# A change to a kernel

A Trainium2 kernel in raw Bass. Each change is traced through the code before it is run; then its result is given, and at the end why.

## The inputs

The reference program's inputs, by name, type and shape:

~~~text
x: float32 [16, 100, 128]
ctx_768: float32 [16, 1444, 96]
L0_attn_wq: float32 [128, 128]
L0_attn_wk: float32 [128, 128]
L0_attn_wv: float32 [128, 128]
L0_xattn_Wq: float32 [128, 1024]
L0_xattn_Wk: float32 [96, 1024]
L0_xattn_Wv: float32 [96, 1024]
L0_xattn_Wo: float32 [1024, 128]
L0_xattn_bo: float32 [128]
L0_ffn_ternary_weight: int32 [128, 128]
L0_ffn_bias: float32 [128]
L0_ffn_act_scale: float32 []
~~~

## The kernel

This version passes the check below. Parts that the changes do not touch are left out, as marked.

~~~python
# ... lines 1 to 8 stand in the diff
    NK, DC = ctx_in.shape[1:]
    DH, H, _ = wqT_in.shape
    T = B * S
    P = nc.NUM_PARTITIONS
    Q = H * S
# ... lines 14 to 19 stand in the diff
    STEPS = NP * NCH
    LAG = 2
    RING = 3
    QT = -(-Q // P)
    PIECES = 3
    PW = 482
    PAT = [0, PW, NK - PW]
    QB = H // 4
    PARTS = 4
    EPS = 1e-5
    MAGIC = 1.5 * 2.0 ** 23
    QMAX = 127.0
# ... lines 32 to 37 stand in the diff
        def two(name, shape, dt=F32):
            return [sb(f"{name}{i}", shape, dt) for i in range(2)]
        def sem(name):
            return stack.enter_context(nc.semaphore(name))
        X = sb("X", [S, B, D])
        M = sb("M", [D, H, DC])
        G = sb("G", [DC, H, D])
        wqT = sb("wqT", [DH, H, D])
        wkT = sb("wkT", [DH, H, DC])
        wvT = sb("wvT", [DH, H, DC])
        wo = sb("wo", [DH, H, D])
        ident = sb("ident", [P, P])
        wself = sb("wself", [D, 5, D])
# ... lines 51 to 60 left out
        q_hi = two("q_hi", [DC + 1, Q], F32R)
        q_lo = two("q_lo", [DC, Q], F32R)
# ... lines 63 to 70 stand in the diff
        pr_lo = sb("pr_lo", [P, RING, PAIR], F32R)
        maxes = sb("maxes", [P, QT, PIECES])
        negmax = sb("negmax", [P, QT])
        negmaxT = sb("negmaxT", [QT, P], F32R)
        sums = sb("sums", [H, S])
        rsums = sb("rsums", [H, S])
        o_sb = sb("o_sb", [DC + 1, Q])
        rrow = sb("rrow", [1, Q])
        rball = sb("rball", [DC, Q])
        st1, st2, st3 = (sb(f"st{i}", [S, 6]) for i in (1, 2, 3))
        mv1, mv2, mv3 = (sb(f"mv{i}", [S, 2]) for i in (1, 2, 3))
        ve1, ve2, ve3 = (sb(f"ve{i}", [S, 1]) for i in (1, 2, 3))
        rs1, rs2, rs3 = (sb(f"rs{i}", [S, 1]) for i in (1, 2, 3))
# ... lines 84 to 87 left out
        qk = two("qk", [D, 2, S])
        V = two("V", [S, D])
        sc = two("sc", [S, S])
        nsmax = two("nsmax", [S, 1])
        ssum = two("ssum", [S, 1])
        rsum = two("rsum", [S, 1])
        prT = two("prT", [S, S])
        x1 = two("x1", [S, D])
        xn2 = two("xn2", [S, D])
        x2T = two("x2T", [D, S])
        x2 = sb("x2", [S, D])
# ... lines 99 to 102 left out
        result = two("result", [S, D])
        banks = stack.enter_context(nc.psum_tensor("banks", [P, 8, 512], F32))
# ... lines 105 to 111 stand in the diff
        rrow_in_s = sem("rrow_in_s")
        out_s = sem("out_s")
        const_s = sem("const_s")
        mg_ready = sem("mg_ready")
        st_ready = sem("st_ready")
        pv_done = sem("pv_done")
        misc_ready = sem("misc_ready")
        max0_ready = sem("max0_ready")
        m_done, g_done = sem("m_done"), sem("g_done")
        exp_done, hi_done = sem("exp_done"), sem("hi_done")
        o_evac = sem("o_evac")
        qhi_done = sem("qhi_done")
        cThi_done, cNhi_done = sem("cThi_done"), sem("cNhi_done")
        sexp_done = sem("sexp_done")
        vchain = sem("vchain")
# ... lines 127 to 132 stand in the diff
        xn1_done, xn2_done, xd_done = sem("xn1_done"), sem("xn2_done"), sem("xd_done")
        wffn_done = sem("wffn_done")
        pchain = sem("pchain")
        cTlo_done, cNlo_done, on_done = sem("cTlo_done"), sem("cNlo_done"), sem("on_done")
        rstd_done = [sem(f"rstd{i}_done") for i in (1, 2, 3)]
        x1b_done, x2b_done = sem("x1b_done"), sem("x2b_done")
        def at_least(eng, s, value):
            if not isinstance(value, int) or value > 0:
# ... lines 141 to 148 stand in the diff
        for what, s in zip(SELF[:-1], (3, 4, 5, 6, 9, 10)):
            AT[s].append((what, 0, 2))
        k = 0
# ... lines 152 to 157 left out
        for what, s in (("T3", 19), ("F", 21)):
            AT[s].append((what, 0, -1))
        LATE = ("q", "y")
        for j in range(QB):
            AT[(0, 2, 5, 8)[j]].append(("q", j, 1))
        AT[12].append(("y", 0, -1))
        AT[15].append(("T2", 0, 2))
        def present(b, away):
            return not isinstance(b, int) or 0 <= b + away < B
        def length(b):
            return sum(present(b, away) for items in AT.values() for _, _, away in items)
        FULLBODY = sum(len(items) for items in AT.values())
        assert FULLBODY % 2 == 0
        def base(b):
            if isinstance(b, int):
                return NSTART + sum(length(i) for i in range(b))
            return NSTART + length(0) - FULLBODY + b * FULLBODY
# ... lines 175 to 186 left out
        def batches(eng, body):
            body(0, 0)
            with eng.Fori(0, LOOPED // 2) as i:
                for h in (0, 1):
# ... lines 191 to 196 stand in the diff
            def __init__(self, eng, s, each):
                self.eng, self.s, self.each = eng, s, each
# ... lines 199 to 218 left out
            def wait(self):
                self.eng.wait_ge(self.s, self.base + self.at)
# ... lines 221 to 250 stand in the diff
                sp.dma_start(q_hi[par][DC:DC + 1, 0:full * P].bitcast(F32),
                             negmaxT[0:full, :].bitcast(F32)).then_inc(row_in_s, 16)
                sp.dma_start(q_hi[par][DC:DC + 1, full * P:Q].bitcast(F32),
                             negmaxT[full:QT, P - (Q - full * P):P].bitcast(F32)).then_inc(row_in_s, 16)
            def move_sums(n):
                sp.wait_ge(o_evac, NP * (n + 1))
                sp.dma_start(sums[:, :], o_sb[DC:DC + 1, :].rearrange("p (h s) -> p h s", h=H)).then_inc(sums_in_s, 16)
                sp.wait_ge(recip_done, n + 1)
                sp.dma_start(rrow[:, :].rearrange("p (h s) -> p h s", h=H), rsums[:, :]).then_inc(rrow_in_s, 16)
            def store(n, par, use):
                sp.wait_ge(misc_free, use + 1)
                sp.dma_start(out[n, :, :], result[par][:, :]).then_inc(out_s, 16)
# ... lines 263 to 265 left out
            def body(b, par):
# ... lines 267 to 273 left out
                if present(b, -1):
                    store(before, 1 - par, use_of(b, "F"))
                if present(b, 1):
                    move_negmax(b + 1, 1 - par, use_of(b, "negmax"))
            batches(sp, body)
# ... lines 279 to 285 stand in the diff
            nc.gpsimd.memset(mask[:, :], 0.0).then_inc(pchain, 1)
            pool.wait_ge(pchain, 2)
# ... lines 288 to 294 left out
            pool.wait_ge(const_s, 4)
            def constant(view, value):
                nc.gpsimd.memset(view.bitcast(F32), value).then_inc(const_s, 1)
# ... lines 298 to 310 stand in the diff
            def power(i, n, ve, mv, rs):
                pool.wait_ge(stats_done[i], n + 1)
                order.link(nc.gpsimd.tensor_tensor(out=ve[:, :], in0=mv[:, 1:2], in1=eps[:, :], op=ALU.add))
                nc.gpsimd.tensor_tensor(out=rs[:, :], in0=ve[:, :], in1=minus_half[:, :],
                                        op=ALU.pow).then_inc(rstd_done[i], 1)
            def residual(n, par):
                nc.gpsimd.tensor_tensor(out=X[:, bass.ds(n, 1), :].rearrange("p a d -> p (a d)"), in0=x1[par][:, :], in1=bo_bc[:, :],
                                        op=ALU.add).then_inc(x1b_done, 1)
# ... lines 319 to 337 stand in the diff
                order.link(nc.gpsimd.partition_broadcast(rball[:, :], rrow[:, :]))
                nc.gpsimd.tensor_tensor(out=o_sb[0:DC, :], in0=o_sb[0:DC, :], in1=rball[:, :],
                                        op=ALU.mult).then_inc(on_done, 1)
            def ffn_input(n):
                power(2, n, ve3, mv3, rs3)
                nc.gpsimd.tensor_tensor(out=x2b[:, :], in0=x2[:, :], in1=fb_bc[:, :], op=ALU.add).then_inc(x2b_done, 1)
# ... lines 344 to 355 stand in the diff
                if present(b, 2):
                    power(0, b + 2, ve1, mv1, rs1)
# ... lines 358 to 363 left out
                if present(b, 2):
                    power(1, b + 2, ve2, mv2, rs2)
                    residual(b + 2, par)
                if present(b, -1):
                    ffn_input(b - 1)
            batches(pool, body)
            order.enter(B)
            normalize(B - 1)
            ffn_input(B - 1)
        @block.scalar
        def _(act):
            def self_exp(n, par):
                act.wait_ge(smax_done, n + 1)
                nc.scalar.activation(sc[par][:, :], sc[par][:, :], ACT.Exp, bias=nsmax[par][:, :],
                                     accum_out=ssum[par][:, :]).then_inc(sexp_done, 1)
            def high_N(n, par, part):
                if part == 0:
                    act.wait_ge(ctx_in_s, (n + 1) * 48)
                    at_least(act, pv_done, (n - 1) * STEPS)
                if part < PARTS - 1:
# ... lines 384 to 391 stand in the diff
                                     ACT.Copy).then_inc(qhi_done, 1)
            def evacuate(n, pair, y_use=None):
                act.wait_ge(pv_done, n * STEPS + (pair + 1) * NCH)
                if y_use is not None:
                    act.wait_ge(misc_ready, y_use + 1)
                nc.scalar.activation(o_sb[:, pair * PAIR:(pair + 1) * PAIR].rearrange("p (a q) -> p a q", a=2),
                                     banks[0:DC + 1, OUT:OUT + 2, 0:BLK], ACT.Copy).then_inc(o_evac, 1)
# ... lines 399 to 422 stand in the diff
                for s in range(STEPS):
                    n = b * STEPS + s
                    pair = banks[:, ST + 2 * (s % 2):ST + 2 * (s % 2) + 2, 0:BLK]
# ... lines 426 to 446 left out
        def _(dve):
# ... lines 448 to 450 left out
            def stats(st, x):
                order.mark(nc.vector.bn_stats(st[:, :], x))
            def aggregate(i, st, mv):
                nc.vector.bn_aggr(mv[:, :], st[:, :]).then_inc(stats_done[i], 1)
            def normalized(i, n, dst, x, mv, rs, done):
                dve.wait_ge(rstd_done[i], n + 1)
                return nc.vector.tensor_scalar(dst, x, mv[:, 0:1], rs[:, :], ALU.subtract, ALU.mult).then_inc(done, 1)
            def row(n):
                return X[:, bass.ds(n, 1), :].rearrange("p a d -> p (a d)")
            def consume(n, par, what, j, use, bank):
# ... lines 461 to 509 left out
                elif what == "T2":
                    nc.vector.tensor_copy(x2T[par][:, :], here[:, 0:S]).then_inc(misc_free, 1)
                elif what == "y":
                    dve.wait_ge(x1b_done, n + 1)
                    nc.vector.tensor_tensor(x2[:, :], here[0:S, 0:D], row(n), ALU.add).then_inc(misc_free, 1)
                    dve.wait_ge(misc_free, use + 1)
                    stats(st3, x2[:, :])
                elif what == "T3":
                    nc.vector.tensor_copy(xdT[:, :], here[:, 0:S]).then_inc(misc_free, 1)
                elif what == "F":
                    dve.wait_ge(x2b_done, n + 1)
                    at_least(dve, out_s, n * 16)
                    nc.vector.tensor_tensor(result[par][:, :], here[0:S, 0:D], x2b[:, :], ALU.add).then_inc(misc_free, 1)
            def quantize(part):
                if part == 0:
                    order.wait()
                    link(nc.vector.tensor_scalar(xneg[:, :], xq[:, :], scl[:, 3:4], 0.0, ALU.mult, ALU.min))
                    link(nc.vector.tensor_scalar(xq[:, :], xq[:, :], scl[:, 3:4], 0.0, ALU.mult, ALU.max))
                elif part == 1:
                    link(nc.vector.scalar_tensor_tensor(out=xq[:, :], in0=xq[:, :], scalar=QMAX, in1=xneg[:, :],
                                                        op0=ALU.min, op1=ALU.add))
                    link(nc.vector.tensor_scalar(xq[:, :], xq[:, :], -QMAX, MAGIC, ALU.max, ALU.add))
                else:
                    nc.vector.tensor_scalar(xq[:, :], xq[:, :], MAGIC, scl[:, 2:3], ALU.subtract,
                                            ALU.mult).then_inc(xd_done, 1)
            def high_T(n, par, half):
# ... lines 536 to 549 stand in the diff
                    dve.wait_ge(rstd_done[0], 1)
                    dve.wait_ge(xn1_done, 1)
                stats(st1, X[:, n, :])
                order.wait()
                aggregate(0, st1, mv1)
# ... lines 555 to 593 stand in the diff
                for s in range(STEPS):
                    n = b * STEPS + s
# ... lines 596 to 606 left out
                    if present(b, -1):
                        if s == 15:
                            normalize3(b - 1)
                        if 16 <= s <= 18:
                            quantize(s - 16)
                    for what, j, away, use, bank in at[s]:
                        if what not in LATE:
                            consume(b + away, par if away == 2 else 1 - par, what, j, use, bank)
                    y_before = s > 0 and "y" in [what for what, *_ in at[s - 1]]
                    if s == 0 or "AO" in whats or y_before:
                        order.wait()
# ... lines 618 to 625 stand in the diff
                        aggregate(1, st2, mv2)
                    if y_before:
                        aggregate(2, st3, mv3)
                    if s == 3 and present(b, -1):
                        dve.wait_ge(sums_in_s, b * 16)
                        nc.vector.reciprocal(rsums[:, :], sums[:, :]).then_inc(recip_done, 1)
                    for what, j, away, use, bank in at[s]:
                        if what in LATE:
                            consume(b + away, par if away == 2 else 1 - par, what, j, use, bank)
            batches(dve, body)
            order.enter(B)
            dve.wait_ge(sums_in_s, B * 16)
            nc.vector.reciprocal(rsums[:, :], sums[:, :]).then_inc(recip_done, 1)
            consume(B - 1, 1, "y", 0, base(B), MISC + base(B) % 2)
            order.wait()
            aggregate(2, st3, mv3)
            normalize3(B - 1)
            for part in range(3):
                quantize(part)
            consume(B - 1, 1, "T3", 0, base(B) + 1, MISC + (base(B) + 1) % 2)
            consume(B - 1, 1, "F", 0, base(B) + 2, MISC + (base(B) + 2) % 2)
        @block.tensor
        def _(pe):
            def fill(n, par, what, j, use, bank):
                at_least(pe, misc_free, use - 1)
                here = banks[:, bank, :]
                if what == "q":
                    for i in range(4):
                        h = 4 * j + i
                        mm = nc.tensor.matmul(here[0:DC, i * S:(i + 1) * S], M[:, h, :], x2T[par][:, :],
                                              start=True, stop=True)
# ... lines 657 to 687 left out
                elif what == "T2":
                    pe.wait_ge(xn2_done, n + 1)
                    mm = nc.tensor.transpose(here[:, 0:S], xn2[par][:, :], ident[0:S, 0:S])
                elif what == "y":
                    pe.wait_ge(on_done, n + 1)
                    for h in range(H):
                        mm = nc.tensor.matmul(here[0:S, 0:D], o_sb[0:DC, h * S:(h + 1) * S], G[:, h, :],
                                              start=(h == 0), stop=(h == H - 1))
                elif what == "T3":
# ... lines 697 to 756 stand in the diff
                if i == 0:
                    at_least(pe, hi_done, b * STEPS + s - 1)
                keys = slice(c * P, (c + 1) * P)
# ... lines 760 to 763 left out
                for a in range(2):
                    q0 = pair * PAIR + a * BLK
                    mm = nc.tensor.matmul(banks[:, ST + 2 * (s % 2) + a, 0:BLK], k, q[:, q0:q0 + BLK],
                                          start=(i == 0), stop=(i == 2))
# ... lines 768 to 779 stand in the diff
                    pe.wait_ge(lo_done, b * STEPS + s + 1)
                r = s % RING
                terms = [(cN_hi[par][:, c, 0:DC + 1], pr_hi, DC + 1), (cN_lo[par][:, c, :], pr_hi, DC),
                         (cN_hi[par][:, c, 0:DC + 1], pr_lo, DC + 1)]
# ... lines 784 to 795 stand in the diff
                        elif s >= LAG:
# ... lines 797 to 803 stand in the diff
                for i in range(3):
                    values(B - 1, 1, s, i)
            for k, what in enumerate(("y", "T3", "F")):
                fill(B - 1, 1, what, 0, base(B) + k, MISC + (base(B) + k) % 2)
def kernel(x, ctx_768, L0_attn_wq, L0_attn_wk, L0_attn_wv, L0_xattn_Wq, L0_xattn_Wk, L0_xattn_Wv,
           L0_xattn_Wo, L0_xattn_bo, L0_ffn_ternary_weight, L0_ffn_bias, L0_ffn_act_scale):
    import numpy as np
    import concourse.bacc as bacc
    from concourse.bass_utils import run_bass_kernel_spmd
    B, S, D = x.shape
    NK, DC = ctx_768.shape[1:]
    DH = 64
    H = L0_xattn_Wq.shape[1] // DH
# ... lines 817 to 824 stand in the diff
    wself = np.stack([wq[order].T, wq[swapped].T, wk[order].T, wk[swapped].T, wv.T], axis=1)
# ... lines 826 to 828 left out
    cos, sin = np.cos(ang).astype(np.float32), np.sin(ang).astype(np.float32)
# ... lines 830 to 841 stand in the diff
    for name, a in named.items():
        a = np.ascontiguousarray(a)
        arrays["in_" + name] = a
        args.append(nc.dram_tensor("in_" + name, a.shape, mybir.dt.from_np(a.dtype), kind="ExternalInput").ap())
    args.append(nc.dram_tensor("out", (B, S, D), mybir.dt.float32, kind="ExternalOutput").ap())
# ... lines 847 to 849 left out
~~~

## The check

Each version is built for the chip and then run in the instruction-level simulator with its race detector on. The run must end, and the outputs must be finite and agree with the reference within bounds. A version can fail by a data race, a semaphore race, a deadlock, NaN or inf, wrong values, a read of memory that it has not written, or a refusal by the build. The simulator fills memory that was never written with NaN and refuses most reads of bytes that still belong to an earlier tile. The race detector takes semaphore waits and drains, with what follows from them, as order. Queue order serves between TensorE's matmuls and transposes, except in the row-tile case below; on another engine it does not order a compute instruction's write after an earlier compute instruction's read, whatever the distance. It also counts as data races, when nothing orders them, two engines on one PSUM bank and 32-partition quadrant, reads included; two matmuls from different row tiles of one tiling mode into one bank and quadrant; and two Pool instructions in which different Q7 cores both read or both write the same 16 partitions, the cores being counted from each operand's start partition. A wait on an engine's compute instruction covers its earlier compute instructions. Most reads of SBUF or PSUM bytes last written under another tensor's name are refused, padding included.

## Change 1, to the kernel above

~~~diff
--- before.py
+++ after.py
@@ -1,8 +1,10 @@
 from contextlib import ExitStack
 import concourse.bass as bass
 from concourse import mybir
-def decoder_layer(nc, x_in, ctx_in, ctxT_in, wself_in, wqT_in, wkT_in, wvT_in, wo_in, bo_in,
-                  tern_in, fbias_in, ascale_in, cos_in, sin_in, out):
+COPIES = [(0, 36, "hi"), (0, 28, "lo"), (0, 36, "hi"), (28, 8, "lo")]
+LOW_AT = 64
+def decoder_layer(nc, x_in, ctx_in, ctx_last_in, ctxT_in, wself_in, wqT_in, wkT_in, wvT_in, wo_in, bo_in,
+                  tern_in, fbias_in, ascale_in, cos_in, sin_in, last_in, out):
     F32, F32R, I32 = mybir.dt.float32, mybir.dt.float32r, mybir.dt.int32
     ALU, ACT, AX = mybir.AluOpType, mybir.ActivationFunctionType, mybir.AxisListType
     B, S, D = x_in.shape
@@ -14,6 +16,8 @@
     NCH = -(-NK // P)
     FULL = NK // P
     REST = NK - FULL * P
+    ROWS = sum(keys for _, keys, _ in COPIES)
+    NT = FULL * P + ROWS
     BLK = 4 * S
     PAIR = 2 * BLK
     NP = Q // PAIR
@@ -32,6 +36,8 @@
     FLT_MAX = 3.4028234663852886e38
     LOOPED = 12
     assert STEPS % RING == 0 and STEPS % 2 == 0 and Q % PAIR == 0 and BLK <= 512
+    assert sum(keys for _, keys, kind in COPIES if kind == "lo") == REST and ROWS <= P
+    assert LOW_AT == sum(keys for _, keys, _ in COPIES[:2]) and COPIES[0][1] == COPIES[2][1] == REST
     with ExitStack() as stack:
         def sb(name, shape, dt=F32):
             return stack.enter_context(nc.sbuf_tensor(name, shape, dt))
@@ -63,8 +69,10 @@
         cT_hi = two("cT_hi", [DC + 1, NCH * P], F32R)
         cT_lo = two("cT_lo", [DC, NCH * P], F32R)
         cN_hi = two("cN_hi", [P, NCH, DC + 2], F32R)
-        cN_lo = two("cN_lo", [P, NCH, DC], F32R)
-        cT_raw = sb("cT_raw", [DC, NK])
+        cN_lo = two("cN_lo", [P, FULL, DC], F32R)
+        last_hi = sb("last_hi", [ROWS, DC], F32R)
+        last = sb("last", [P, 2])
+        cT_raw = sb("cT_raw", [DC, NT])
         cN_raw = sb("cN_raw", [P, NCH, DC])
         pr = sb("pr", [P, 2, PAIR])
         pr_hi = sb("pr_hi", [P, RING, PAIR], F32R)
@@ -105,7 +113,10 @@
         ST, OUT, MISC = 0, 4, 6
         block = stack.enter_context(nc.Block())
         x_in_s, x_rest_s = sem("x_in_s"), sem("x_rest_s")
-        w_in_s, small_in_s = sem("w_in_s"), sem("small_in_s")
+        self_in_s = sem("self_in_s")
+        last_in_s = sem("last_in_s")
+        wqk_in_s, wvo_in_s = sem("wqk_in_s"), sem("wvo_in_s")
+        ffn_in_s = sem("ffn_in_s")
         ctx_in_s = sem("ctx_in_s")
         row_in_s = sem("row_in_s")
         sums_in_s = sem("sums_in_s")
@@ -127,6 +138,7 @@
         lo_done = sem("lo_done")
         misc_free = sem("misc_free")
         max0_done = sem("max0_done")
+        last_done = sem("last_done")
         negmax_done, recip_done = sem("negmax_done"), sem("recip_done")
         rope_done, smax_done = sem("rope_done"), sem("smax_done")
         stats_done = [sem(f"stats{i}_done") for i in (1, 2, 3)]
@@ -141,8 +153,10 @@
                 eng.wait_ge(s, value)
         SELF = ("T1", "QK", "V", "S", "PT", "AO", "T2")
         START = [("T1", 0), ("T1", 1), ("QK", 0), ("V", 0), ("QK", 1), ("V", 1), ("S", 0), ("S", 1),
-                 ("PT", 0), ("PT", 1), ("AO", 0), ("AO", 1), ("T2", 0), ("T2", 1)]
-        NSTART = len(START) + QB + 1
+                 ("PT", 0), ("PT", 1), ("AO", 0), ("T2", 0)] + [("q", j) for j in range(QB)] + [
+                 ("AO", 1), ("T2", 1), ("negmax", 0)]
+        NSTART = len(START)
+        BETWEEN = {0: ("q", 2), 1: ("q", 3), 2: ("AO", 1), 4: ("T2", 1)}
         MAXES = [0, 1, 2, 1, 1, 2, 1, 3, 3, 2, 2, 3, 1, 2, 3, 2, 2, 2, 2, 2, 2]
         MAX_END = len(MAXES)
         AT = {s: [] for s in range(STEPS)}
@@ -191,6 +205,8 @@
                     body(i * 2 + (1 + h), 1 - h)
             for b in range(LOOPED + 1, B):
                 body(b, b % 2)
+        def chunk(s):
+            return (s + FULL) % NCH
         def qtile(t):
             return min(t * P, Q - P)
         class Order:
@@ -221,30 +237,33 @@
             def link(self, ins):
                 self.mark(ins)
                 self.wait()
-        GBANKS = [4, 5, 0, 1]
         @block.sync
         def _(sp):
             sp.dma_start(X[:, 0:2, :], x_in[0:2, :, :].rearrange("b s d -> s b d")).then_inc(x_in_s, 16)
             for dst, src in ((wself[:, :, :], wself_in), (cosT[:, :], cos_in), (sinT[:, :], sin_in)):
-                sp.dma_start(dst, src).then_inc(small_in_s, 16)
-            for dst, src in ((wqT, wqT_in), (wkT, wkT_in), (wvT, wvT_in), (wo, wo_in)):
-                sp.dma_start(dst[:, :, :], src).then_inc(w_in_s, 16)
+                sp.dma_start(dst, src).then_inc(self_in_s, 16)
+            sp.dma_start(last[:, :], last_in).then_inc(last_in_s, 16)
+            for dst, src in ((wqT, wqT_in), (wkT, wkT_in)):
+                sp.dma_start(dst[:, :, :], src).then_inc(wqk_in_s, 16)
             def load_ctx(n):
                 sp.dma_start(cT_raw[:, :], ctxT_in[n, :, :]).then_inc(ctx_in_s, 16)
                 sp.dma_start(cN_raw[:, 0:FULL, :],
                              ctx_in[n, 0:FULL * P, :].rearrange("(p j) d -> p j d", j=FULL)).then_inc(ctx_in_s, 16)
-                sp.dma_start(cN_raw[0:REST, FULL, :], ctx_in[n, FULL * P:NK, :]).then_inc(ctx_in_s, 16)
+                sp.dma_start(cN_raw[0:ROWS, FULL, :], ctx_last_in[n, :, :]).then_inc(ctx_in_s, 16)
             load_ctx(0)
             for dst, src in ((bo_bc[:, :], bo_in.rearrange("(a d) -> a d", a=1).to_broadcast([S, D])),
                              (fb_bc[:, :], fbias_in.rearrange("(a d) -> a d", a=1).to_broadcast([S, D])),
                              (tern[:, :], tern_in), (scl[:, 0:1], ascale_in.to_broadcast([S, 1]))):
-                sp.dma_start(dst, src).then_inc(small_in_s, 16)
+                sp.dma_start(dst, src).then_inc(ffn_in_s, 16)
+            for dst, src in ((wvT, wvT_in), (wo, wo_in)):
+                sp.dma_start(dst[:, :, :], src).then_inc(wvo_in_s, 16)
             sp.dma_start(X[:, 2:B, :], x_in[2:B, :, :].rearrange("b s d -> s b d")).then_inc(x_rest_s, 16)
             def split_done(n):
                 sp.wait_ge(cThi_done, 2 * (n + 1))
                 sp.wait_ge(cNhi_done, n + 1)
                 sp.wait_ge(cTlo_done, n + 1)
                 sp.wait_ge(cNlo_done, n + 1)
+                sp.wait_ge(last_done, n + 1)
             def move_negmax(n, par, use):
                 sp.wait_ge(misc_free, use + 1)
                 full = Q // P
@@ -279,7 +298,7 @@
             move_sums(B - 1)
             store(B - 1, 1, base(B) + 2)
             sp.wait_ge(out_s, 16 * B)
-        NCONST = 4 + 2 * 7
+        NCONST = 4 + 2 * 6
         @block.gpsimd
         def _(pool):
             nc.gpsimd.memset(ident[:, :], 0.0).then_inc(pchain, 1)
@@ -298,13 +317,15 @@
                 made[0] += 1
                 pool.wait_ge(const_s, made[0])
             def padding(i):
-                constant(cT_hi[i][:, NK:NCH * P], 0.0)
-                constant(cT_lo[i][:, NK:NCH * P], 0.0)
+                constant(cT_hi[i][:, NT:NCH * P], 0.0)
+                constant(cT_lo[i][:, NT:NCH * P], 0.0)
                 constant(cN_hi[i][:, FULL, :], 0.0)
-                constant(cN_lo[i][:, FULL, :], 0.0)
-                constant(cT_hi[i][DC:DC + 1, 0:NK], 1.0)
+                constant(cT_hi[i][DC:DC + 1, 0:NT], 1.0)
                 constant(cN_hi[i][:, 0:FULL, DC:DC + 2], 1.0)
-                constant(cN_hi[i][0:REST, FULL, DC:DC + 2], 1.0)
+                pool.wait_ge(last_in_s, 16)
+                nc.gpsimd.tensor_copy(cN_hi[i][:, FULL, DC:DC + 1], last[:, 1:2]).then_inc(const_s, 1)
+                made[0] += 1
+                pool.wait_ge(const_s, made[0])
             order = Order(pool, pchain, 4)
             order.count = 2
             order.base = 2
@@ -319,19 +340,17 @@
             def split_T(n, par, rows_in=0):
                 pool.wait_ge(cThi_done, 2 * (n + 1))
                 at_least(pool, st_ready, (n - 1) * STEPS)
-                half = NK // 2
+                half = NT // 2
                 nc.gpsimd.tensor_tensor(out=cT_lo[par][:, 0:half], in0=cT_raw[:, 0:half],
                                         in1=cT_hi[par][0:DC, 0:half].bitcast(F32), op=ALU.subtract)
                 at_least(pool, rrow_in_s, rows_in * 16)
-                nc.gpsimd.tensor_tensor(out=cT_lo[par][:, half:NK], in0=cT_raw[:, half:NK],
-                                        in1=cT_hi[par][0:DC, half:NK].bitcast(F32), op=ALU.subtract).then_inc(cTlo_done, 1)
+                nc.gpsimd.tensor_tensor(out=cT_lo[par][:, half:NT], in0=cT_raw[:, half:NT],
+                                        in1=cT_hi[par][0:DC, half:NT].bitcast(F32), op=ALU.subtract).then_inc(cTlo_done, 1)
             def split_N(n, par):
                 pool.wait_ge(cNhi_done, n + 1)
                 at_least(pool, pv_done, (n - 1) * STEPS)
-                nc.gpsimd.tensor_tensor(out=cN_lo[par][:, 0:FULL, :], in0=cN_raw[:, 0:FULL, :],
-                                        in1=cN_hi[par][:, 0:FULL, 0:DC].bitcast(F32), op=ALU.subtract)
-                nc.gpsimd.tensor_tensor(out=cN_lo[par][0:REST, FULL, :], in0=cN_raw[0:REST, FULL, :],
-                                        in1=cN_hi[par][0:REST, FULL, 0:DC].bitcast(F32), op=ALU.subtract).then_inc(cNlo_done, 1)
+                nc.gpsimd.tensor_tensor(out=cN_lo[par][:, :, :], in0=cN_raw[:, 0:FULL, :],
+                                        in1=cN_hi[par][:, 0:FULL, 0:DC].bitcast(F32), op=ALU.subtract).then_inc(cNlo_done, 1)
             def normalize(n):
                 if isinstance(n, int):
                     pool.wait_ge(rrow_in_s, (n + 1) * 16)
@@ -344,12 +363,13 @@
             for n in (0, 1):
                 power(0, n, ve1, mv1, rs1)
             padding(0)
+            pool.wait_ge(ffn_in_s, 16 * 4)
+            power(1, 0, ve2, mv2, rs2)
+            residual(0, 0)
             split_T(0, 0)
+            power(1, 1, ve2, mv2, rs2)
+            residual(1, 1)
             split_N(0, 0)
-            pool.wait_ge(small_in_s, 16 * 7)
-            for n in (0, 1):
-                power(1, n, ve2, mv2, rs2)
-                residual(n, n)
             padding(1)
             def body(b, par):
                 order.enter(b)
@@ -384,8 +404,7 @@
                     chunks = slice(part * FULL // (PARTS - 1), (part + 1) * FULL // (PARTS - 1))
                     nc.scalar.activation(cN_hi[par][:, chunks, 0:DC], cN_raw[:, chunks, :], ACT.Copy)
                 else:
-                    nc.scalar.activation(cN_hi[par][0:REST, FULL, 0:DC], cN_raw[0:REST, FULL, :],
-                                         ACT.Copy).then_inc(cNhi_done, 1)
+                    nc.scalar.activation(last_hi[:, :], cN_raw[0:ROWS, FULL, :], ACT.Copy).then_inc(cNhi_done, 1)
             def high_q(n, par, j, use, bank):
                 act.wait_ge(misc_ready, use + 1)
                 nc.scalar.activation(q_hi[par][0:DC, j * BLK:(j + 1) * BLK], banks[0:DC, bank, 0:BLK],
@@ -399,24 +418,23 @@
             def g_bank(j):
                 act.wait_ge(mg_ready, 5 + j)
                 nc.scalar.activation(G[:, 4 * j:4 * j + 4, :],
-                                     banks[0:DC, GBANKS[j], :].rearrange("p (h d) -> p h d", h=4),
+                                     banks[0:DC, MISC + j % 2, :].rearrange("p (h d) -> p h d", h=4),
                                      ACT.Copy).then_inc(g_done, 1)
             for j in range(4):
+                if 1 <= j <= 2:
+                    self_exp(j - 1, j - 1)
                 act.wait_ge(mg_ready, j + 1)
                 nc.scalar.activation(M[:, 4 * j:4 * j + 4, :],
                                      banks[:, j, 0:4 * DC].rearrange("p (h d) -> p h d", h=4),
                                      ACT.Copy).then_inc(m_done, 1)
             act.wait_ge(const_s, NCONST // 2 + 2)
+            for j in range(QB):
+                k = START.index(("q", j))
+                high_q(0, 0, j, k, MISC + k % 2)
             for part in range(PARTS):
                 high_N(0, 0, part)
-            for j in range(2):
+            for j in range(4):
                 g_bank(j)
-            for n in range(2):
-                self_exp(n, n)
-            for j in range(2, 4):
-                g_bank(j)
-            for j in range(QB):
-                high_q(0, 0, j, len(START) + j, MISC + (len(START) + j) % 2)
             act.wait_ge(const_s, NCONST)
             def body(b, par):
                 at = body_uses(b)
@@ -536,14 +554,22 @@
                 if half == 0:
                     dve.wait_ge(ctx_in_s, (n + 1) * 48)
                     at_least(dve, st_ready, (n - 1) * STEPS)
-                keys = slice(half * NK // 2, (half + 1) * NK // 2)
+                keys = slice(half * NT // 2, (half + 1) * NT // 2)
                 nc.vector.tensor_copy(cT_hi[par][0:DC, keys], cT_raw[:, keys]).then_inc(cThi_done, 1)
+            def last_chunk(n, par):
+                dve.wait_ge(cNhi_done, n + 1)
+                nc.vector.scalar_tensor_tensor(out=cN_hi[par][0:ROWS, FULL, 0:DC], in0=last_hi[:, :].bitcast(F32),
+                                               scalar=last[0:ROWS, 0:1], in1=cN_raw[0:ROWS, FULL, :],
+                                               op0=ALU.mult, op1=ALU.add).then_inc(last_done, 1)
             def normalize3(n):
                 dve.wait_ge(rstd_done[2], n + 1)
                 order.mark(nc.vector.tensor_scalar(xq[:, :], x2[:, :], mv3[:, 0:1], rs3[:, :], ALU.subtract, ALU.mult))
             def start(what, n):
                 k = START.index((what, n))
-                consume(n, n, what, 0, k, MISC + k % 2)
+                if what == "q":
+                    consume(0, 0, what, n, k, MISC + k % 2)
+                else:
+                    consume(n, n, what, 0, k, MISC + k % 2)
             dve.wait_ge(x_in_s, 16)
             for n in (0, 1):
                 if n:
@@ -555,39 +581,46 @@
                 normalized(0, n, xn1[n][:, :], X[:, n, :], mv1, rs1, xn1_done)
             for what, n in START[:2]:
                 start(what, n)
+            dve.wait_ge(self_in_s, 16 * 3)
+            for what, n in START[2:8]:
+                start(what, n)
             dve.wait_ge(const_s, NCONST // 2 + 2)
             high_T(0, 0, 0)
             high_T(0, 0, 1)
-            dve.wait_ge(small_in_s, 16 * 7)
-            for what, n in START[2:10]:
+            for what, n in START[8:10]:
                 start(what, n)
             order.wait()
-            for n in (0, 1):
-                if n:
-                    dve.wait_ge(rstd_done[1], 1)
-                    dve.wait_ge(xn2_done, 1)
-                start("AO", n)
-                order.wait()
-                aggregate(1, st2, mv2)
-                normalized(1, n, xn2[n][:, :], x1[n][:, :], mv2, rs2, xn2_done)
-            start("T2", 0)
-            start("T2", 1)
+            start("AO", 0)
+            order.wait()
+            aggregate(1, st2, mv2)
+            normalized(1, 0, xn2[0][:, :], x1[0][:, :], mv2, rs2, xn2_done)
+            for use in (("T2", 0), ("q", 0), ("q", 1)):
+                start(*use)
+            for t in range(QT):
+                dve.wait_ge(max0_ready, t + 1)
+                nc.vector.tensor_reduce(maxes[:, t, 0:1], banks[:, PIECES * (t % 2):PIECES * (t % 2) + PIECES, 0:PW],
+                                        AX.XY, ALU.max).then_inc(max0_done, 1)
+                if t in BETWEEN:
+                    start(*BETWEEN[t])
+                    if BETWEEN[t] == ("AO", 1):
+                        order.wait()
+                        dve.wait_ge(xn2_done, 1)
+                        aggregate(1, st2, mv2)
+                elif t == 5:
+                    last_chunk(0, 0)
+                elif t == 3:
+                    normalized(1, 1, xn2[1][:, :], x1[1][:, :], mv2, rs2, xn2_done)
+            dve.wait_ge(max0_done, QT)
+            nc.vector.tensor_scalar(negmax[:, :], maxes[:, :, 0], -1.0, None, ALU.mult).then_inc(negmax_done, 1)
+            start("negmax", 0)
+            dve.wait_ge(ffn_in_s, 16 * 4)
             nc.vector.tensor_scalar(wffn[:, :], tern[:, :], 1.0, None, ALU.subtract).then_inc(wffn_done, 1)
             link(nc.vector.tensor_scalar(scl[:, 1:2], scl[:, 0:1], 0.0, None, ALU.mult))
             link(nc.vector.tensor_scalar(scl[:, 3:4], scl[:, 0:1], 1e-5, scl[:, 1:2], ALU.max, ALU.add))
             link(nc.vector.reciprocal(scl[:, 3:4], scl[:, 3:4]))
             link(nc.vector.tensor_scalar(scl[:, 2:3], scl[:, 0:1], 1e-5, FLT_MAX, ALU.max, ALU.min))
-            for j in range(QB):
-                k = len(START) + j
-                consume(0, 0, "q", j, k, MISC + k % 2)
-            for t in range(QT):
-                dve.wait_ge(max0_ready, t + 1)
-                nc.vector.tensor_reduce(maxes[:, t, 0:1], banks[:, PIECES * (t % 2):PIECES * (t % 2) + PIECES, 0:PW],
-                                        AX.XY, ALU.max).then_inc(max0_done, 1)
-            dve.wait_ge(max0_done, QT)
-            nc.vector.tensor_scalar(negmax[:, :], maxes[:, :, 0], -1.0, None, ALU.mult).then_inc(negmax_done, 1)
-            consume(0, 0, "negmax", 0, NSTART - 1, MISC + (NSTART - 1) % 2)
             dve.wait_ge(x_rest_s, 16)
+            dve.wait_ge(const_s, NCONST)
             def body(b, par):
                 at = body_uses(b)
                 order.enter(b)
@@ -618,8 +651,14 @@
                     dve.wait_ge(exp_done, n + 1)
                     dve.wait_ge(hi_done, n + 1)
                     at_least(dve, pv_done, n - RING + 1)
-                    nc.vector.tensor_tensor(pr_lo[:, s % RING, :], pr[:, s % 2, :],
-                                            pr_hi[:, s % RING, :].bitcast(F32), ALU.subtract).then_inc(lo_done, 1)
+                    if chunk(s) < FULL:
+                        low, rows = pr_lo, slice(0, P)
+                    else:
+                        low, rows = pr_hi, slice(LOW_AT, LOW_AT + REST)
+                    nc.vector.tensor_tensor(low[rows, s % RING, :], pr[rows, s % 2, :],
+                                            pr_hi[rows, s % RING, :].bitcast(F32), ALU.subtract).then_inc(lo_done, 1)
+                    if s == 9 and present(b, 1):
+                        last_chunk(b + 1, 1 - par)
                     if s == 0 and present(b, 2):
                         aggregate(0, st1, mv1)
                     if "AO" in whats:
@@ -697,60 +736,67 @@
                     pe.wait_ge(xd_done, n + 1)
                     mm = nc.tensor.transpose(here[:, 0:S], xq[:, :], ident[0:S, 0:S])
                 elif what == "F":
+                    if isinstance(n, int):
+                        pe.wait_ge(wffn_done, 1)
                     pe.wait_ge(misc_free, use)
                     mm = nc.tensor.matmul(here[0:S, 0:D], xdT[:, :], wffn[:, :], start=True, stop=True)
                 mm.then_inc(misc_ready, 1)
             def start(what, n):
                 k = START.index((what, n))
-                fill(n, n, what, 0, k, MISC + k % 2)
-            def m_banks():
-                for j in range(4):
-                    for i in range(4):
-                        mm = nc.tensor.matmul(banks[:, j, i * DC:(i + 1) * DC], wqT[:, 4 * j + i, :],
-                                              wkT[:, 4 * j + i, :], start=True, stop=True)
-                    mm.then_inc(mg_ready, 1)
+                if what == "q":
+                    fill(0, 0, what, n, k, MISC + k % 2)
+                else:
+                    fill(n, n, what, 0, k, MISC + k % 2)
+            def m_bank(j):
+                for i in range(4):
+                    mm = nc.tensor.matmul(banks[:, j, i * DC:(i + 1) * DC], wqT[:, 4 * j + i, :],
+                                          wkT[:, 4 * j + i, :], start=True, stop=True)
+                mm.then_inc(mg_ready, 1)
             def g_bank(j):
-                if GBANKS[j] < 4:
-                    pe.wait_ge(m_done, GBANKS[j] + 1)
+                at_least(pe, g_done, j - 1)
                 for i in range(4):
-                    mm = nc.tensor.matmul(banks[0:DC, GBANKS[j], i * D:(i + 1) * D], wvT[:, 4 * j + i, :],
+                    mm = nc.tensor.matmul(banks[0:DC, MISC + j % 2, i * D:(i + 1) * D], wvT[:, 4 * j + i, :],
                                           wo[:, 4 * j + i, :], start=True, stop=True)
                 mm.then_inc(mg_ready, 1)
             pe.wait_ge(const_s, 4)
             start("T1", 0)
             start("T1", 1)
-            pe.wait_ge(w_in_s, 64)
-            m_banks()
-            pe.wait_ge(small_in_s, 16 * 7)
+            pe.wait_ge(self_in_s, 16 * 3)
             for what, n in START[2:6]:
                 start(what, n)
-            g_bank(0)
-            g_bank(1)
-            start("S", 0)
-            start("S", 1)
-            g_bank(2)
-            g_bank(3)
-            for what, n in START[8:]:
-                start(what, n)
+            pe.wait_ge(wqk_in_s, 32)
+            m_bank(0)
+            for j, what in enumerate(("S", "PT")):
+                start(what, 0)
+                start(what, 1)
+                m_bank(j + 1)
+            start("AO", 0)
+            m_bank(3)
+            start("T2", 0)
             pe.wait_ge(m_done, 4)
-            pe.wait_ge(g_done, 4)
-            for j in range(QB):
-                k = len(START) + j
-                fill(0, 0, "q", j, k, MISC + k % 2)
+            start("q", 0)
+            start("q", 1)
             pe.wait_ge(cThi_done, 2)
-            pe.wait_ge(qhi_done, QB)
             for t in range(QT):
+                pe.wait_ge(qhi_done, (qtile(t) + P - 1) // BLK + 1)
                 at_least(pe, max0_done, t - 1)
                 for p in range(PIECES):
                     mm = nc.tensor.matmul(banks[:, PIECES * (t % 2) + p, 0:PW], q_hi[0][0:DC, qtile(t):qtile(t) + P],
                                           cT_hi[0][0:DC, PAT[p]:PAT[p] + PW], start=True, stop=True)
                 mm.then_inc(max0_ready, 1)
-            fill(0, 0, "negmax", 0, NSTART - 1, MISC + (NSTART - 1) % 2)
+                if t in BETWEEN:
+                    start(*BETWEEN[t])
+                elif t in (5, 7, 9, 11):
+                    if t == 5:
+                        pe.wait_ge(misc_free, NSTART - 1)
+                        pe.wait_ge(wvo_in_s, 32)
+                    g_bank((t - 5) // 2)
+            pe.wait_ge(g_done, 4)
+            start("negmax", 0)
             pe.wait_ge(max0_done, QT)
-            pe.wait_ge(wffn_done, 1)
             pe.wait_ge(const_s, NCONST)
             def scores(b, par, s, i):
-                pair, c = divmod(s, NCH)
+                pair, c = s // NCH, chunk(s)
                 if s == 0 and i == 0:
                     pe.wait_ge(row_in_s, (b + 1) * 32)
                     pe.wait_ge(cTlo_done, b + 1)
@@ -768,12 +814,21 @@
                 if i == 2:
                     mm.then_inc(st_ready, 1)
             def values(b, par, s, i):
-                pair, c = divmod(s, NCH)
-                if s == 0 and i == 0:
+                pair, c = s // NCH, chunk(s)
+                if c == FULL:
+                    if i == 0:
+                        if s == 0:
+                            pe.wait_ge(last_done, b + 1)
+                        at_least(pe, o_evac, b * NP + pair)
+                        pe.wait_ge(lo_done, b * STEPS + s + 1)
+                        for a in range(2):
+                            mm = nc.tensor.matmul(banks[0:DC + 1, OUT + a, 0:BLK], cN_hi[par][:, c, 0:DC + 1],
+                                                  pr_hi[:, s % RING, a * BLK:(a + 1) * BLK], start=True, stop=False)
+                        mm.then_inc(pv_done, 1)
+                    return
+                if s == 1 and i == 0:
                     pe.wait_ge(cNhi_done, b + 1)
                     pe.wait_ge(cNlo_done, b + 1)
-                if c == 0 and i == 0:
-                    at_least(pe, o_evac, b * NP + pair)
                 if i == 0:
                     pe.wait_ge(hi_done, b * STEPS + s + 1)
                 if i == 2:
@@ -784,12 +839,13 @@
                 k, e, m = terms[i]
                 for a in range(2):
                     mm = nc.tensor.matmul(banks[0:m, OUT + a, 0:BLK], k, e[:, r, a * BLK:(a + 1) * BLK],
-                                          start=(c == 0 and i == 0), stop=(c == NCH - 1 and i == 2))
+                                          start=False, stop=(s % NCH == NCH - 1 and i == 2))
                 if i == 2:
                     mm.then_inc(pv_done, 1)
             def body(b, par):
                 at = body_uses(b)
                 for s in range(STEPS):
+                    slots = 6
                     for i in range(6):
                         if i < 3:
                             scores(b, par, s, i)
@@ -797,7 +853,7 @@
                             values(b, par, s - LAG, i - 3)
                         elif present(b, -1):
                             values(b - 1, 1 - par, STEPS + s - LAG, i - 3)
-                        for what, j, away, use, bank in at[s][i * len(at[s]) // 6:(i + 1) * len(at[s]) // 6]:
+                        for what, j, away, use, bank in at[s][i * len(at[s]) // slots:(i + 1) * len(at[s]) // slots]:
                             fill(b + away, par if away == 2 else 1 - par, what, j, use, bank)
             batches(pe, body)
             for s in range(STEPS - LAG, STEPS):
@@ -817,8 +873,13 @@
     P = 128
     full = NK // P
     ctx = np.asarray(ctx_768)
+    rows = np.concatenate([full * P + first + np.arange(keys) for first, keys, _ in COPIES])
+    ctx_last = ctx[:, rows]
     ctxT = np.concatenate([ctx[:, :full * P].reshape(B, P, full, DC).transpose(0, 3, 2, 1).reshape(B, DC, full * P),
-                           ctx[:, full * P:].transpose(0, 2, 1)], axis=2)
+                           ctx_last.transpose(0, 2, 1)], axis=2)
+    last = np.zeros((P, 2), dtype=np.float32)
+    last[:len(rows), 0] = np.concatenate([np.full(keys, -1.0 if kind == "lo" else 0.0) for _, keys, kind in COPIES])
+    last[:len(rows), 1] = 1.0 + last[:len(rows), 0]
     order = np.concatenate([np.arange(0, D, 2), np.arange(1, D, 2)])
     swapped = np.concatenate([order[D // 2:], order[:D // 2]])
     wq, wk, wv = (np.asarray(w) for w in (L0_attn_wq, L0_attn_wk, L0_attn_wv))
@@ -830,12 +891,12 @@
     def by_head(w):
         return np.asarray(w).reshape(w.shape[0], H, DH).transpose(2, 1, 0)
     named = {
-        "x": np.asarray(x), "ctx": ctx, "ctxT": ctxT, "wself": wself,
+        "x": np.asarray(x), "ctx": ctx, "ctx_last": ctx_last, "ctxT": ctxT, "wself": wself,
         "wqT": by_head(L0_xattn_Wq), "wkT": by_head(L0_xattn_Wk), "wvT": by_head(L0_xattn_Wv),
         "wo": np.asarray(L0_xattn_Wo).reshape(H, DH, D).transpose(1, 0, 2),
         "bo": np.asarray(L0_xattn_bo), "tern": np.asarray(L0_ffn_ternary_weight).T,
         "fbias": np.asarray(L0_ffn_bias), "ascale": np.asarray(L0_ffn_act_scale).reshape(1, 1),
-        "cos": np.concatenate([cos, cos]), "sin": np.concatenate([sin, -sin]),
+        "cos": np.concatenate([cos, cos]), "sin": np.concatenate([sin, -sin]), "last": last,
     }
     nc = bacc.Bacc("TRN2", target_bir_lowering=False, num_devices=1)
     arrays, args = {}, []
~~~

### Trace

1. Hunks in order.
- Header: `COPIES` and `LOW_AT`; new inputs `ctx_last_in`, `last_in`; `ROWS`, `NT`.
- Buffers: `cN_lo` shrinks to FULL chunks, `last_hi` and `last` are new, `cT_raw` becomes NT wide.
- Semaphores: `self_in_s`, `last_in_s`, `wqk_in_s`, `wvo_in_s`, `ffn_in_s` and `last_done` appear.
- `START` is reordered and includes q and negmax; `BETWEEN`; `chunk(s)` puts the partial chunk first.
- SP: DMA order and `split_done`. Pool: padding, splits, startup order.
- ACT: `last_hi`, G from banks 6/7, order of `high_q`. DVE: `last_chunk`, interleaved startup, low part into `pr_hi`.
- PE: startup order, `g_bank` in MISC, `values` with one term for the partial chunk. Host: duplicated rows.

2. Sizes. The assert gives REST = 36. `MAXES` has 21 entries summing to 39 = 3 * 13, so QT = 13, which fits S = 100, H = 16, Q = 1600, BLK 400, PAIR 800, NP 2. Three windows of 482 fit NK = 1444, so FULL = 11, NCH = 12, STEPS = 24. ROWS = 36+28+36+8 = 108, NT = 1408+108 = 1516, below 1536. These sizes are inferred, but the asserts hold with them.

3. Is the packed last chunk the right sum? Rows 0-35 hold p_hi with c_hi, and rows 36-63 hold p_hi with c_lo of keys 0-27. Rows 64-99 are overwritten by `low, rows = pr_hi, slice(LOW_AT, LOW_AT + REST)`, giving p_lo with c_hi. Rows 100-107 hold p_hi with c_lo of keys 28-35. `last` column 0 is 0 or -1, so `last_chunk` yields raw rounded, or raw minus hi. Column 1 is 1 on hi rows only, so the sum row counts p_hi + p_lo once. Rows 108-127 are zero in `cN_hi` and `last`. The arithmetic closes.

4. Ring order in the body. At s=0, chunk 11; s=1, chunk 0; s=12, chunk 11 again; s=23, chunk 10. PE for chunk 11 waits `lo_done` for that step, then adds one `pv_done`. DVE had waited `hi_done` and `pv_done` n-2. The in-place operands all start at partition 64. PE has `start=True` only on chunk 11 and `stop` at s%12 = 11. `o_evac` is awaited at s=0 and s=12. This holds.

5. Can `last_chunk(n)` overwrite `cN_hi` that is still read? It waits `cNhi_done`, n+1, and ACT's `high_N` part 0 waits `pv_done` (n-1)*STEPS, so batch n-2 is finished. Reuse of `cN_raw` by the loads goes through `split_done`, which now has `last_done`. `last_hi` is rewritten only after the next context load is seen. The ACT step holding part 3 is left out, so whether DVE's stall at s=9 is always released cannot be shown from print.

6. Constants. `padding(i)` makes six increments (five `constant` calls and the copy), so NCONST = 4+12 = 16 and NCONST//2+2 = 10 = 4+6. DVE waits 10 before `high_T`, and the added `dve.wait_ge(const_s, NCONST)` covers `cN_hi[1]`. `last` is awaited through `last_in_s`. These counts agree.

7. Startup indices of `START`: T1 0,1; QK0 2, V0 3, QK1 4, V1 5; S 6,7; PT 8,9; AO0 10; T2-0 11; q0..q3 12..15; AO1 16; T2-1 17; negmax 18. NSTART = 19. The banks alternate 6/7.

8. Each fill begins with `at_least(pe, misc_free, use - 1)`, which covers uses 0 to use-2, not the immediately preceding use. Which fill reads the result of the use directly before it? QK0 (2) needs T1-0 (0), covered by 1. T2-0 has its own `xn2_done` wait. AO0 (10) follows PT1 (9) and needs PT0 (8), covered by 9. F has an explicit `pe.wait_ge(misc_free, use)`.

9. q0 has use 12, so PE waits `misc_free` >= 11, meaning uses 0..10 are consumed. Its matmul reads `x2T[par][:, :]` with par 0. Who writes it? DVE's T2 consume: `nc.vector.tensor_copy(x2T[par][:, :], here[:, 0:S]).then_inc(misc_free, 1)`, use 11, which raises `misc_free` from 11 to 12. A wait for 11 does not include it.

10. Does another PE wait close this? The sequence is `start("T2", 0)`, `pe.wait_ge(m_done, 4)`, `start("q", 0)`. `m_done` comes from ACT copying M banks; the fourth needs `mg_ready` 4, raised by `m_bank(3)`, issued before T2-0. ACT's chain up to there needs `smax_done` and PE, never the T2 copy. The T2-0 fill's `xn2_done` wait covers DVE up to the `xn2[0]` write only, and the T2 consume comes after it. The q branch prints its loop straight after `if what == "q":`, with no wait inside.

11. Was it covered before? Old indices put T2-0 at 12, T2-1 at 13 and q0 at 14, so the wait was 13 and included T2-0. The reorder removed that intervening use. q1 has use 13 and waits 12, so it is ordered; only q0 is exposed. The write of `x2T[0]` by DVE and the read by PE are unordered, and DVE can copy only after the transpose completes while PE goes straight on. PE may well read bytes not yet written.

12. Rest of startup. q2 waits 13 and q3 waits 14, both met by DVE before or between tiles. At t=2 AO1's `st2` write follows the aggregate through `rstd_done[1]` >= 1, and `mv2` reuse waits `xn2_done` 1. At t=5 PE waits `misc_free` 18, met after DVE's t=4 item, so G may use banks 6/7; `g_done` j-1 guards their reuse, and negmax waits for 4. `qhi_done` needed: t=3 gives 2, t=6 gives 3, t=9 gives 4. No cycle appears in the printed lines.

13. Weighing: the missing edge between the T2-0 copy into `x2T[0]` and the q0 matmul exists on every schedule, at startup, ahead of anything in the body. It would be reported as a data race. The same bytes are also unwritten if PE arrives first, so a never-written read or NaN is the secondary form. The unseen ACT step is only a small doubt beside it. The forecast is a data race.

Verdict before the run: it fails with a data race (chance of passing: 4 in 100).

### Result

The version failed with a data race.

~~~text
RaceCondition: Single-core race (core 0)
WRITE(x2T0) without proper synchronization with prior op READ(x2T0) which is PE instruction #38, but this WRITE is only synchronized with PE instructions through #34.
Prior Instruction I-3533 :  PE Matmult out=[dt.float32@banks_set+3372:[[4096, 96], [1, 100]]] in=[dt.float32@x2T0_set:[[100, 128], [1, 100]], dt.float32@M_set+288:[[1536, 128], [1, 96]]] start_tensor_calc=True stop_tensor_calc=True tile_size=(128, 128) tile_position=(0, 0)  update:S[misc_ready]++1
Current Instruction I-1570 : DVE TensorCopy wait:S[misc_ready]>=12 out=[dt.float32@x2T0_set:[[100, 128], [1, 100]]] in=[dt.float32@banks_set+3584:[[4096, 128], [1, 100]]]  update:S[misc_free]++1
~~~

## Trying a fix

Steps 9 to 11 found it: PE #38 is a `q` 0 matmul reading `x2T0`; DVE I-1570 is the T2-0 copy, waiting `misc_ready` 12. PE must wait for `misc_free` 12. Waiting before `start("q", 0)` mends the sole short gap among the printed fills.

~~~diff
--- before.py
+++ after.py
@@ -775,4 +775,5 @@
             start("T2", 0)
             pe.wait_ge(m_done, 4)
+            pe.wait_ge(misc_free, START.index(("q", 0)))
             start("q", 0)
             start("q", 1)
~~~

The index of `q` 0 is 12, and the T2-0 copy raises `misc_free` to 12, so all four `q` 0 matmuls follow the write. DVE takes T2-0 before it consumes `q` 0 and needs only the transpose already issued, so no cycle arises. The remaining risk is a second fault hidden behind this one, in the interleaved startup or in the left-out ACT step that precedes `last_chunk`. Chance of passing: 80 in 100.

The patched version passed the check.

The run confirms the wait for 12 and shows no second fault in the interleaved startup or around `last_chunk`; the patched version was not run on a chip. The patch cures the fault. It adds one startup wait on a copy that `q` 0 reads anyway, so it gives up only the unsafe overlap of that copy and keeps the whole reorder. The printed lines show no other place to mend.

## Why change 1 failed

The gate `at_least(pe, misc_free, use - 1)` frees the bank of two uses back; it does not cover the data that the previous use leaves in SBUF. The rule comes from the code's semaphore arithmetic and the message. Before the change, `("T2", 1)` stood between `T2` 0 and `q` 0, so the same gate happened to include the copy.

A chip would be harmed: the Trainium skill's architecture overview states that engines run in parallel and synchronize only through semaphores, so PE can read `x2T0` before DVE's copy has written it (not run).

The trace in hindsight. The forecast was right, and steps 9 and 10, which hold, decided it. Recounted: NSTART 19, NCONST 16, `MAXES` sum 39, old `q` 0 at use 14 with wait 13, `qhi_done` 2, 3 and 4 at tiles 3, 6 and 9. The message prints 100, 128 and 96, and the `M` row of 1536 gives 16 heads, confirming part of step 2's inferred sizes. Step 5 left the ACT body's placement of part 3 open; the patched version ran to its end, so DVE's wait before `last_chunk` is released.

To carry over. When a reorder makes a consumer the very next use of a two-bank ring whose gate is `use - 1`, check whether its operand is written by the consumption of the use just before; that gate frees the bank but does not cover the data.
